# A change to a kernel

A Trainium2 kernel in Tile. Each change is traced through the code before it is run; then its result is given, and at the end why.

## The kernel

This version passes the check below. Parts that the changes do not touch are left out, as marked.

~~~python
from contextlib import ExitStack
from itertools import accumulate
import concourse.bass as bass
import concourse.tile as tile
from concourse import mybir
from concourse.masks import make_identity
from concourse._compat import with_exitstack
FP = mybir.dt.float32
I32 = mybir.dt.int32
BF = mybir.dt.bfloat16
AF = mybir.ActivationFunctionType
ALU = mybir.AluOpType
PSUM = bass.MemoryType.PSUM
P = 128
N = 512
C = 256
NC = N // P
KC = C // P
HID = 512
KH = HID // P
ALPHA = 0.2
EPS = 1e-5
NEG = -(2.0**100)
# ... lines 24 to 28 left out
PACK = P // MHA_DIM
GAT_HEADS = 4
GAT_DIM = C // GAT_HEADS
TERMS = 4
FLOOR = -(2.0**60)
TINY = 1e-30
IN_FLIGHT = 4
CELL = NC * (C + 5)
ROW = N + 10
SMALL = 320
# ... lines 39 to 44 stand in the diff
    def __init__(self, kind, *shape):
        self.kind, self.shape = kind, shape
        self.users = 0
        self.first = self.last = self.slot = None
    @property
    def ap(self):
        flat = Buffer.at[self.kind][self.slot]
        n = 1
        for s in self.shape:
            n *= s
        names = "abcd"[: len(self.shape)]
        return flat[:, :n].rearrange(
            f"p ({' '.join(names)}) -> p {' '.join(names)}", **dict(zip(names, self.shape))
        )
    def __getitem__(self, index):
        return self.ap[index]
    def part(self, first=None, count=1):
        if first is None:
            first, count = 0, self.shape[0]
        return [(self, k) for k in range(first, first + count)]
# ... lines 65 to 68 left out
        return self.ap[index]
    def part(self, *_):
        return [self.key]
# ... lines 72 to 78 stand in the diff
    DRAIN = {"pe": 0.2, "act": 0.0, "dve": 0.0, "pool": 0.03, "sp": 0.0}
    def __init__(self):
# ... lines 81 to 89 stand in the diff
            for w in self.writers.get(k, ()):
                preds[id(w)] = w
        for k in writes:
            for w in self.writers.get(k, ()):
                preds[id(w)] = w
            for r in self.readers.get(k, ()):
                preds[id(r)] = r
        for k in reads:
            self.readers.setdefault(k, []).append(op)
        for k in writes:
            self.writers[k] = [op]
            self.readers[k] = []
        for b in {id(k[0]): k[0] for k in [*reads, *writes] if isinstance(k[0], Buffer)}.values():
            op.buffers.append(b)
            b.users += 1
        op.preds = list(preds.values())
        for p in op.preds:
# ... lines 107 to 116 stand in the diff
        held = {}
        left = {}
        program, held_from, peaks = {}, {}, {}
        count = {}
        for op in self.ops:
            op.at = count[op.graph] = count.get(op.graph, -1) + 1
            for b in op.buffers:
                if b.first is None:
                    b.first = op.at
                b.last = op.at
        for op in self.ops:
            kinds = program.setdefault(
                op.graph, {k: [0] * (count[op.graph] + 2) for k in BUFFERS}
            )
            for b in op.buffers:
                if b.kind in BUFFERS:
                    kinds[b.kind][op.at] += op.at == b.first
                    kinds[b.kind][op.at + 1] -= op.at == b.last
        for op in self.ops:
# ... lines 136 to 195 left out
        waiting = {e: [] for e in engine_free}
        missing = {id(op): len(op.preds) for op in self.ops}
        for op in self.ops:
            if not op.preds:
                waiting[op.engine].append(op)
        placed = []
        while len(placed) < len(self.ops):
            best = None
            for e, ops in waiting.items():
                starts = []
                for op in ops:
                    start = place(op, max(engine_free[e], op.ready), False)
                    if start is not None:
                        starts.append((start, op))
                if starts:
                    now = min(s for s, _ in starts)
                    if best is None or now < best[0]:
                        best = now, e, min((o for s, o in starts if s <= now), key=lambda o: o.due)
            assert best is not None, "no op can go on"
            start, e, op = best
# ... lines 216 to 222 stand in the diff
                    t = op.end + self.HOP
                    if b.kind in BUFFERS:
                        free[b.kind].append((t, b.slot))
                        held[op.graph][b.kind] -= 1
                        held_from[op.graph, b.kind][b.last + 1] += 1
                        peaks.pop((op.graph, b.kind), None)
                    else:
                        psum[b.slot] = t
            left[op.graph] -= 1
            if not left[op.graph]:
                del held[op.graph]
            for s in op.succs:
                s.ready = max(s.ready, op.end + (self.HOP if s.engine != e else 0.0))
                missing[id(s)] -= 1
                if missing[id(s)] == 0:
                    waiting[s.engine].append(s)
# ... lines 239 to 242 left out
def adj_preln_kernel(
# ... lines 244 to 266 left out
    W_3: bass.AP,
    a_3: bass.AP,
    out: bass.AP,
):
    nc = tc.nc
    B = x.shape[0]
    const = ctx.enter_context(tc.tile_pool(name="const", bufs=1))
    ident = const.tile([P, P], FP, name="ident")
    make_identity(nc, ident)
    ident_bf = const.tile([P, P], BF, name="ident_bf")
    nc.vector.tensor_copy(ident_bf, ident)
    ones = const.tile([P, P], FP, name="ones")
    nc.vector.memset(ones, 1.0)
    neg_half = const.tile([P, NC], FP, name="neg_half")
    nc.vector.memset(neg_half, -0.5)
    eps = const.tile([P, NC], FP, name="eps")
    nc.vector.memset(eps, EPS)
    tiny = const.tile([P, NC], FP, name="tiny")
# ... lines 285 to 303 stand in the diff
    self_biasT = const.tile([P, NC, N], BF, name="self_biasT")
    alone = const.tile([P, NC], FP, name="alone")
    mlp1_sb = weights(mlp1_w, "mlp1_sb")
    mlp1_bc = column(mlp1_b, "mlp1_bc")
    fc_sb = weights(W_fc, "fc_sb", TERMS)
    mlp2_sb = weights(mlp2_w, "mlp2_sb")
    mlp2_bc = column(mlp2_b, "mlp2_bc")
    hand_sb = weights(W_hand, "hand_sb", TERMS)
    l1_sb = weights(W_1, "l1_sb", TERMS)
    qkv_sb = weights(w_qkv, "qkv_sb")
    w1_sb = weights(w1, "w1_sb")
    b1_bc = column(b1, "b1_bc")
    w2_sb = weights(w2, "w2_sb")
# ... lines 317 to 391 stand in the diff
    Buffer.at = {
        kind: [work.tile([P, n], FP, name=f"{kind}{k}") for k in range(BUFFERS[kind])]
        for kind, n in (("x", NC * C), ("cell", CELL), ("row", ROW))
    }
    Buffer.at["bank"] = banks
    smalls = [work.tile([P, SMALL], FP, name=f"smalls{k}") for k in range(IN_FLIGHT)]
# ... lines 398 to 403 stand in the diff
        def __init__(self, i):
            self.i = i
            self.small_at = {}
        def small(self, name, *shape):
            n = 1
            for s in shape:
                n *= s
            k = self.i % IN_FLIGHT
            if name not in self.small_at:
                self.small_at[name] = sum(m for _, m in self.small_at.values()), n
            at = self.small_at[name][0]
            flat = smalls[k][:, at : at + n]
            names = "abc"[: len(shape)]
            ap = flat.rearrange(
# ... lines 418 to 429 stand in the diff
            rstd = self.small(f"rstd{n}", NC)
            off = self.small(f"off{n}", NC)
            for c in range(NC):
                def emit(c=c):
                    dve.bn_stats(stats[:, c, :], src[:, c, :])
                    dve.bn_aggr(mv[:, c, :], stats[:, c, :])
                self.op("dve", 0.58, [src.part(c)], [stats, mv], emit)
# ... lines 437 to 451 left out
            for c in range(NC):
                self.op(
                    "act", 0.62, [src.part(c), off, rstd], [xn.part(c)],
                    lambda c=c: act.activation(
                        xn[:, c, :], src[:, c, :], func,
                        bias=off[:, c : c + 1], scale=rstd[:, c : c + 1],
# ... lines 458 to 460 left out
        def transposed(self, src, g=None, b=None):
            t = Buffer("cell", KC, N)
            for k in range(KC):
                tp = Buffer("bank", N)
                def emit(k=k, tp=tp):
                    for c in range(NC):
                        pe.transpose(
                            tp[:, c * P : (c + 1) * P], src[:, c, k * P : (k + 1) * P], ident
                        )
                self.op("pe", 0.54, [src], [tp, t.part(k)], emit)
                def emit(k=k, tp=tp):
                    if g is None:
                        act.activation(t[:, k, :], tp.ap, AF.Copy)
                    else:
                        act.activation(
                            t[:, k, :], tp.ap, AF.Identity,
                            bias=b[:, k : k + 1], scale=g[:, k : k + 1],
                        )
                self.op("act", 0.6 if g is None else 0.78, [tp], [t.part(k)], emit)
            return t
        def channels_first(self, src, w, cols, dst, bias=None):
            nk = w.shape[1]
            for m in range(2 * len(dst)):
                mm = Buffer("bank", N)
# ... lines 485 to 491 stand in the diff
                            start=(k == 0), stop=(k == nk - 1),
                        ),
                    )
                d, i = dst[m // 2], m % 2
                def emit(m=m, mm=mm, d=d, i=i):
                    if bias is None:
                        act.activation(d[:, i, :], mm.ap, AF.Copy)
                    else:
                        act.activation(d[:, i, :], mm.ap, AF.Relu, bias=bias[:, m : m + 1])
                self.op("act", 0.6 if bias is None else 0.69, [mm], [d.part(i)], emit)
        def nodes_first(self, src, w, cols, n, c, mm, dst):
            nk = w.shape[1]
            def emit():
                for k in range(nk):
                    pe.matmul(
                        mm[:, :n],
                        src[k // 2][:, k % 2, c * P : (c + 1) * P],
                        w[:, k, cols : cols + n],
# ... lines 510 to 516 stand in the diff
                for c in range(NC):
                    pe.transpose(bc[:, c * P : (c + 1) * P], col(c).to_broadcast([P, P]), ident)
            self.op("pe", 0.47, [*holder, *after], [bc, *dst], emit)
            return bc
        def row_of(self, holder, col, dst=()):
            r = Buffer("row", N)
            bc = self.rows_ps([holder], col, (), [r, *dst])
            self.op("act", 0.6, [bc], [r], lambda: act.activation(r.ap, bc.ap, AF.Copy))
            return r
        def gat_probabilities(self, holder, term, n, bias=None, biasT=None, own=False, after=()):
            f2_ps = self.rows_ps(holder, lambda c: term(1)[:, c : c + 1], after)
            s = self.small(f"s{n}", NC)
            top = self.small(f"top{n}", NC)
            if bias is None:
                def emit():
                    dve.reduce_max(top[:, :1], f2_ps.ap, axis=mybir.AxisListType.X)
                    dve.tensor_scalar(s.ap, term(0), top[:, :1], None, op0=ALU.add)
                self.op("dve", 1.6, [f2_ps, *holder], [top, s], emit)
# ... lines 535 to 541 stand in the diff
                        ),
                    )
                def emit():
                    if own:
                        dve.tensor_max(top.ap, top.ap, term(1))
                    dve.scalar_tensor_tensor(
                        s.ap, top.ap, FLOOR, term(0), op0=ALU.max, op1=ALU.add
                    )
                self.op("dve", 0.65 if own else 0.5, [top, *holder], [top, s], emit)
            m = self.small(f"m{n}", NC)
            w = self.small(f"w{n}", NC)
            def emit():
                dve.scalar_tensor_tensor(m.ap, s.ap, ALPHA, s.ap, op0=ALU.mult, op1=ALU.max)
                dve.scalar_tensor_tensor(
                    w.ap, term(0), ALPHA, m.ap, op0=ALU.mult, op1=ALU.subtract
                )
            self.op("dve", 0.8, [s, *holder], [m, w], emit)
# ... lines 559 to 567 stand in the diff
                            w_row[:, None, :].to_broadcast([P, 2, N]),
                        ),
                    )
            f1_ps = self.rows_ps(holder, lambda c: term(2)[:, c : c + 1], [w_row])
            for j in range(NC):
                ph, i = p[j // 2], j % 2
                reads = [f1_ps, *holder, w_row if biasT is None else ph.part(i)]
                self.op(
                    "dve", 0.75, reads, [ph.part(i)],
                    lambda j=j, ph=ph, i=i: dve.scalar_tensor_tensor(
                        ph[:, i, :], f1_ps.ap, term(3)[:, j : j + 1],
                        w_row.ap if biasT is None else ph[:, i, :],
                        op0=ALU.max, op1=ALU.add,
# ... lines 581 to 589 left out
        def lonely(self, v, n, y, split):
            add = Buffer("row", 2, n)
            def emit():
                pool.tensor_add(add.ap, v[:, 0:2, :], v[:, 2:4, :])
                pool.tensor_add(add[:, 0, :], add[:, 0, :], add[:, 1, :])
            self.op("pool", 1.94, [v], [add], emit)
            mm = Buffer("bank", N)
            mean = Buffer("row", n)
            self.op(
                "pe", 0.47, [add], [mm, mean],
                lambda: pe.matmul(mm[:, :n], ones, add[:, 0, :], start=True, stop=True),
            )
            self.op(
                "act", 0.39, [mm], [mean],
                lambda: act.activation(mean.ap, mm[:, :n], AF.Copy, scale=1.0 / N),
            )
            def emit():
                h = split
                pool.tensor_mul(
                    y.ap.rearrange("p c (h d) -> p c h d", h=h),
                    mean[:, : n // h * h]
                    .rearrange("p (h d) -> p h d", h=h)[:, None, :, : C // h]
# ... lines 612 to 618 stand in the diff
            self.op(
                "dve", 0.9 if big else 0.51, [parts], [e],
                lambda: dve.tensor_scalar_min(e.ap, y(), 0.0),
# ... lines 622 to 626 left out
            if twice:
                self.op(
                    "act", 1.14 if big else 0.72, [e], [e],
                    lambda: act.activation(e.ap, e.ap, AF.Exp, bias=minus_one),
                )
            self.op(
                "dve", 1.3 if big else 0.8, [e, parts], [parts],
                lambda: dve.scalar_tensor_tensor(
                    y(), e.ap, -1.0, y(), op0=ALU.add, op1=ALU.max
# ... lines 636 to 651 left out
        def attended(self, p, v, y, add):
            w1 = self.W1
            for c in range(NC):
                mm = Buffer("bank", N)
                for js in ((0, 2), (2, 4)) if c < 2 else ((0, 4),):
                    def emit(c=c, mm=mm, js=js):
                        for j in range(*js):
                            pe.matmul(
                                mm[:, :w1],
                                p[j // 2][:, j % 2, c * P : (c + 1) * P],
                                v[:, j, :],
                                start=(j == 0),
                                stop=(j == NC - 1),
                            )
                    halves = p[js[0] // 2 : (js[1] + 1) // 2]
                    reads = [*halves, v, y.part(c)] if add else [*halves, v]
                    to = [] if add else y.part(c)
                    self.op("pe", 0.87 * len(halves) + 0.06, reads, [mm, to], emit)
                rinv = self.small(f"rinv{c}", 1)
                def emit(c=c, mm=mm, rinv=rinv):
                    if add:
                        dve.tensor_max(rinv.ap, mm[:, C + TERMS : w1], tiny[:, :1])
                        dve.reciprocal(rinv.ap, rinv.ap)
                        dve.scalar_tensor_tensor(
                            y[:, c, :], mm[:, :C], rinv.ap, y[:, c, :], op0=ALU.mult, op1=ALU.add
                        )
                    else:
                        dve.reciprocal(rinv.ap, mm[:, C + TERMS : w1])
# ... lines 680 to 685 stand in the diff
            hT = self.transposed(xn)
            r1T = [Buffer("cell", 2, N) for _ in range(KH // 2)]
            self.channels_first([hT], mlp1_sb, 0, r1T, bias=mlp1_bc)
            h1 = [Buffer("cell", 2, HID + TERMS) for _ in range(NC // 2)]
            for at, n in ((C, C + TERMS), (0, C)):
                for c in range(NC):
                    mm = Buffer("bank", N)
                    to = [(h1[c // 2], (c % 2, at))]
                    self.nodes_first(r1T, fc_sb, at, n, c, mm, to)
                    self.op(
                        "act", 0.39, [mm], [to],
                        lambda c=c, at=at, n=n, mm=mm: act.activation(
                            h1[c // 2][:, c % 2, at : at + n], mm[:, :n], AF.Copy
# ... lines 699 to 703 left out
            def emit():
                for i in range(2):
                    act.activation(f[:, 2 * i : 2 * i + 2, :], h1[i][:, :, HID:], AF.Copy)
# ... lines 707 to 719 left out
            def emit():
                for c in range(NC):
                    pe.matmul(
                        rs[:, c : c + 1], sums[:, 0, c * P : (c + 1) * P], ones[:, :1],
                        start=True, stop=True,
                    )
# ... lines 726 to 730 left out
            for m in range(KH):
                mm = Buffer("bank", N)
                y, i = yT[m // 2], m % 2
                for jh in range(2):
                    def emit(m=m, mm=mm, jh=jh):
                        for i in range(2):
                            pe.matmul(
                                mm.ap, h1[jh][:, i, m * P : (m + 1) * P], p[jh][:, i, :],
                                start=(jh + i == 0), stop=(jh + i == 2),
                            )
                    half = left if m < 2 else right
# ... lines 742 to 761 left out
            for g in range(2):
# ... lines 763 to 765 left out
                tp = Buffer("bank", 2, C)
                def emit(g=g, tp=tp):
                    for c in range(2):
                        for k in range(KC):
                            n0 = (2 * g + c) * P
                            pe.transpose(
                                tp[:, c, k * P : (k + 1) * P], r2T[:, k, n0 : n0 + P], ident
                            )
# ... lines 774 to 784 left out
        def add_to_xt(self, y):
            xt = self.xt
# ... lines 787 to 807 left out
        def layer2(self):
            xt = self.xt
# ... lines 810 to 816 left out
            for c in range(0, NC, 2):
# ... lines 818 to 820 left out
                self.op(
                    "act", 0.6, [mm], [v.part(c, 2)],
                    lambda c=c, mm=mm: act.activation(v[:, c : c + 2, :], mm.ap, AF.Copy),
                )
            y = Buffer("cell", NC, C)
            for g in range(KC):
                self.mha(g, qT, kT, v, y)
            self.op("pool", 2.35, [y, xn], [y], lambda: pool.tensor_add(y.ap, y.ap, xn.ap))
            xa = self.normalized(y, AF.Identity, 1)
            xaT = self.transposed(xa, ln1_g_bc, ln1_b_bc)
            h1T = Buffer("cell", KC, N)
            self.channels_first([xaT], w1_sb, 0, [h1T], bias=b1_bc)
            for g in range(2):
                s = slice(2 * g, 2 * g + 2)
                def emit(s=s):
                    pool.tensor_mul(
                        xa[:, s, :], xa[:, s, :], ln1_g_row[:, None, :].to_broadcast([P, 2, C])
                    )
# ... lines 839 to 847 stand in the diff
            )
            z = Buffer("cell", NC, C)
            for c in range(0, NC, 2):
                mm = Buffer("bank", 2, C)
                for i in range(2):
                    self.pair_first(h1T, w2_sb, 0, c + i, mm, i, z.part(c + i))
                self.op(
                    "dve", 0.69, [mm, xa.part(c, 2)], [z.part(c, 2)],
                    lambda c=c, mm=mm: dve.tensor_add(
                        z[:, c : c + 2, :], mm.ap, xa[:, c : c + 2, :]
                    ),
                )
            xb = self.normalized(z, AF.Identity, 0)
# ... lines 861 to 867 stand in the diff
                )
            self.add_to_xt(xb)
        def pair_first(self, src, w, cols, c, mm, i, dst):
            nk = w.shape[1]
            def emit():
                for k in range(nk):
                    pe.matmul(
                        mm[:, i, :],
                        src[:, k, c * P : (c + 1) * P],
                        w[:, k, cols : cols + C],
# ... lines 878 to 884 stand in the diff
            low = self.small(f"lows{g}", NC, PACK)
            sums = self.small(f"sums{g}", NC, PACK)
            rinv = self.small(f"rinvs{g}", NC, PACK)
            for c0 in range(0, NC, 2):
                pT = [Buffer("cell", NC, 2, P) for _ in range(PACK)]
                for c in (c0, c0 + 1):
                    sc = [Buffer("bank", N) for _ in range(PACK)]
                    def emit(c=c, sc=sc):
                        for h, d in enumerate(heads):
                            pe.matmul(
                                sc[h].ap,
                                qT[d, g, c * P : (c + 1) * P],
                                kT[d, g, :],
                                start=True,
                                stop=True,
                            )
                    p = [Buffer("cell", 2, N) for _ in range(PACK // 2)]
                    n = g * NC + c
                    before = [(self, "done", n % 2, h) for h in range(PACK)]
                    reads = [qT.part(g), kT.part(g), before]
                    self.op("pe", 1.2, reads, [*sc, *p], emit)
# ... lines 906 to 912 stand in the diff
                                op0=ALU.add, op1=ALU.min, accum_out=low[:, c, h : h + 1],
                            ),
                        )
                        self.op(
                            "act", 0.9, [half, low], [half, sums],
                            lambda h=h, c=c, p=p: act.activation(
                                p[h // 2][:, h % 2, :], p[h // 2][:, h % 2, :], AF.Exp,
                                scale=-1.0, bias=low[:, c, h : h + 1],
                                accum_out=sums[:, c, h : h + 1],
                            ),
                        )
                        tp = Buffer("bank", NC, P)
                        def emit(h=h, tp=tp, p=p):
                            for j in range(NC):
                                pe.transpose(
                                    tp[:, j, :], p[h // 2][:, h % 2, j * P : (j + 1) * P], ident
                                )
                        done = [(self, "done", n % 2, h)]
                        reads = [half, valued] if c == c0 else [half]
# ... lines 932 to 939 left out
                def emit(acc=acc, pT=pT):
                    for j in range(NC):
                        for h, d in enumerate(heads):
                            pe.matmul(
                                acc[d, :],
                                v[:, j, g * P + d.start : g * P + d.stop],
                                pT[h][:, j, :, :].rearrange("p c i -> p (c i)"),
                                start=(j == 0),
                                stop=(j == NC - 1),
                            )
                reads = [(pT[h], c) for h in range(PACK) for c in (c0, c0 + 1)]
# ... lines 951 to 959 left out
                def emit(r=r, back=back):
                    for i in range(2):
                        pe.transpose(back[:, i, :, :], r[:, i, :], ident)
                self.op("pe", 0.27, [r], [back], emit)
                def emit(c0=c0, back=back):
                    cs = slice(c0, c0 + 2)
                    dve.reciprocal(rinv[:, cs, :], sums[:, cs, :])
                    dve.tensor_mul(
                        y[:, cs, g * P : (g + 1) * P].rearrange("p c (h d) -> p c h d", h=PACK),
                        back.ap,
                        rinv[:, cs, :, None].to_broadcast([P, 2, PACK, MHA_DIM]),
                    )
                self.op("dve", 0.7, [back, sums], [rinv, y], emit)
        W3 = GAT_DIM + 1
        def layer3(self):
# ... lines 975 to 985 left out
                def emit(c=c, mm=mm):
                    act.activation(
                        f[:, c, :, :].rearrange("p t h -> p (t h)"), mm[:, C:n], AF.Copy
                    )
                    act.activation(
                        heads_of(q[:, c, :])[:, :, :GAT_DIM], heads_of(mm[:, :C]), AF.Copy
                    )
                self.op("act", 0.57, [mm], [f, q.part(c)], emit)
            def emit():
                ones_at = q.ap.rearrange("p c (h d) -> p (c h) d", h=GAT_HEADS)
                pool.memset(ones_at[:, :, GAT_DIM:], 1.0)
# ... lines 997 to 999 left out
            after = []
            for h in range(GAT_HEADS):
                p, top = self.gat_probabilities(
                    [f], lambda t, h=h: f[:, :, t, h], h % 2, mask_bias, mask_biasT, False, after
                )
                after = [top]
                first = min(h * w3, GAT_HEADS * w3 - P)
                at = h * w3 - first
                mm = Buffer("bank", NC, P)
                for c in range(NC):
                    def emit(c=c, p=p, mm=mm, first=first):
                        for j in range(NC):
                            pe.matmul(
                                mm[:, c, :],
                                p[j // 2][:, j % 2, c * P : (c + 1) * P],
                                q[:, j, first : first + P],
                                start=(j == 0),
                                stop=(j == NC - 1),
                            )
                    self.op("pe", 1.02, [q, y.part(c), *p], [mm], emit)
                rinv = self.small(f"rinvh{h % 2}", NC, 1)
                def emit(h=h, mm=mm, rinv=rinv, at=at):
                    hs = slice(h * GAT_DIM, (h + 1) * GAT_DIM)
                    dve.tensor_max(rinv.ap, mm[:, :, at + GAT_DIM : at + w3], tiny[:, :, None])
                    dve.reciprocal(rinv.ap, rinv.ap)
                    for c in range(NC):
                        dve.scalar_tensor_tensor(
                            y[:, c, hs], mm[:, c, at : at + GAT_DIM], rinv[:, c, :], y[:, c, hs],
                            op0=ALU.mult, op1=ALU.add,
                        )
                self.op("dve", 1.45, [mm, y], [rinv, y], emit)
            self.elu_to_xt(y)
# ... lines 1032 to 1043 stand in the diff
    behind = {}
    for op in plan.order():
        traced = len(block.instructions)
        op.emit()
        for ins in block.instructions[traced:]:
            if ins.engine in behind:
                tc.add_manual_dep(
                    ins,
                    behind[ins.engine],
# ... lines 1053 to 1057 left out
            behind[ins.engine] = ins.name
_INS = [
    "x", "adj",
# ... lines 1061 to 1090 left out
~~~

## The check

Each version is built for the chip and then run in the instruction-level simulator with its race detector on. The run must end, and the outputs must be finite and agree with the reference within bounds. A version can fail by a data race, a semaphore race, a deadlock, NaN or inf, wrong values, a read of memory that it has not written, or a refusal by the build. The simulator fills memory that was never written with NaN and refuses most reads of bytes that still belong to an earlier tile. Tile gives a tile its slot at its first write; tiles of one tag take their slots in the order in which the code first writes them, while other ready work may be reordered; a deadlock over slots is found when the kernel is built. The race detector takes semaphore waits and drains, with what follows from them, as order. Queue order serves between TensorE's matmuls and transposes, except in the row-tile case below; on another engine it does not order a compute instruction's write after an earlier compute instruction's read, whatever the distance. It also counts as data races, when nothing orders them, two engines on one PSUM bank and 32-partition quadrant, reads included; two matmuls from different row tiles of one tiling mode into one bank and quadrant; and two Pool instructions in which different Q7 cores both read or both write the same 16 partitions, the cores being counted from each operand's start partition. A wait on an engine's compute instruction covers its earlier compute instructions. Most reads of SBUF or PSUM bytes last written under another tensor's name are refused, padding included.

## Change 1, to the kernel above

~~~diff
--- before.py
+++ after.py
@@ -39,6 +39,7 @@
 BUFFERS = {"x": IN_FLIGHT, "cell": 28, "row": 9}
 BANKS = 8
 PERIOD = 100.0
+CLOSE = 0.3
 class Buffer:
     GRAIN = 128
     at = {}
@@ -72,7 +73,7 @@
 class Op:
     __slots__ = (
         "engine", "length", "emit", "buffers", "preds", "succs", "tail", "due", "ready", "end",
-        "graph", "at",
+        "graph", "at", "lag",
     )
 class Plan:
     HOP = 0.05
@@ -81,9 +82,9 @@
         self.ops = []
         self.writers = {}
         self.readers = {}
-    def add(self, graph, engine, length, reads, writes, emit):
+    def add(self, graph, engine, length, reads, writes, emit, lag):
         op = Op()
-        op.engine, op.length, op.emit, op.graph = engine, length, emit, graph
+        op.engine, op.length, op.emit, op.graph, op.lag = engine, length, emit, graph, lag
         op.buffers, op.succs, op.ready = [], [], 0.0
         preds = {}
         for k in reads:
@@ -107,10 +108,12 @@
             p.succs.append(op)
         self.ops.append(op)
     def order(self):
+        last = self.ops[-1].graph - IN_FLIGHT + 1
         for op in reversed(self.ops):
             after = max((s.tail for s in op.succs if s.graph == op.graph), default=0.0)
-            op.tail = op.length + self.HOP + after
-            op.due = op.graph * PERIOD - op.tail
+            op.tail = op.length + op.lag + self.HOP + after
+            late = max(op.graph - last, 0)
+            op.due = (op.graph - late + CLOSE * late) * PERIOD - op.tail
         engine_free = {e: 0.0 for e in self.DRAIN}
         free = {kind: [(0.0, i) for i in range(n)] for kind, n in BUFFERS.items()}
         psum = [0.0] * BANKS
@@ -216,7 +219,7 @@
             waiting[e].remove(op)
             place(op, start, True)
             engine_free[e] = start + op.length
-            op.end = engine_free[e] + self.DRAIN[e]
+            op.end = engine_free[e] + self.DRAIN[e] + op.lag
             for b in op.buffers:
                 b.users -= 1
                 if b.users == 0:
@@ -285,19 +288,22 @@
     nc.vector.memset(tiny, TINY)
     minus_one = const.tile([P, 1], FP, name="minus_one")
     nc.vector.memset(minus_one, -1.0)
+    loaded = {}
     def weights(w, name, extra=0):
         k, f = w.shape
         t = const.tile([P, k // P, f + extra], FP, name=name)
-        nc.sync.dma_start(t[:, :, :f], w.rearrange("(k p) f -> p k f", p=P))
+        loaded[name] = t[:, :, :f], w.rearrange("(k p) f -> p k f", p=P)
         return t
     def column(v, name):
         t = const.tile([P, v.shape[0] // P], FP, name=name)
         nc.scalar.dma_start(t, v.rearrange("(k p) -> p k", p=P))
         return t
-    def on_all_partitions(v, pool, name):
+    def on_all_partitions(v):
         n = v.shape[0]
-        t = pool.tile([P, n], FP, name=name)
-        nc.scalar.dma_start(t, bass.AP(tensor=v.tensor, offset=v.offset, ap=[[0, P], [1, n]]))
+        return bass.AP(tensor=v.tensor, offset=v.offset, ap=[[0, P], [1, n]])
+    def row(v, name):
+        t = const.tile([P, v.shape[0]], FP, name=name)
+        loaded[name] = t, on_all_partitions(v)
         return t
     mask_bias = const.tile([P, NC, N], BF, name="mask_bias")
     mask_biasT = const.tile([P, NC, N], BF, name="mask_biasT")
@@ -317,75 +323,13 @@
     l3_sb = weights(W_3, "l3_sb", TERMS * GAT_HEADS)
     ln1_g_bc = column(ln1_g, "ln1_g_bc")
     ln1_b_bc = column(ln1_b, "ln1_b_bc")
-    ln1_g_row = on_all_partitions(ln1_g, const, "ln1_g_row")
-    ln1_b_row = on_all_partitions(ln1_b, const, "ln1_b_row")
-    ln2_g_row = on_all_partitions(ln2_g, const, "ln2_g_row")
-    ln2_b_row = on_all_partitions(ln2_b, const, "ln2_b_row")
-    with tc.tile_pool(name="setup", bufs=1) as setup:
-        b2_row = on_all_partitions(b2, setup, "b2_row")
-        nc.vector.tensor_add(ln1_b_row, ln1_b_row, b2_row)
-        adj_sb = setup.tile([P, NC, N], I32, name="adj_sb")
-        nc.sync.dma_start(adj_sb, adj.rearrange("(c p) j -> p c j", p=P))
-        nc.vector.tensor_scalar(mask_bias, adj_sb, 0.0, NEG, op0=ALU.is_le, op1=ALU.mult)
-        self_bias = setup.tile([P, NC, N], BF, name="self_bias")
-        nc.vector.tensor_copy(self_bias, mask_bias)
-        off_diag = setup.tile([P, P], FP, name="off_diag")
-        nc.vector.tensor_scalar(off_diag, ident, -1.0, 1.0, op0=ALU.mult, op1=ALU.add)
-        for c in range(NC):
-            d = slice(c * P, (c + 1) * P)
-            nc.vector.tensor_mul(self_bias[:, c, d], self_bias[:, c, d], off_diag)
-        top = setup.tile([P, NC], FP, name="top")
-        nc.vector.reduce_max(top, mask_bias, axis=mybir.AxisListType.X)
-        nc.vector.tensor_scalar(alone, top, 0.0, None, op0=ALU.is_lt)
-        with tc.tile_pool(name="setup_ps", bufs=2, space=PSUM) as setup_ps:
-            for bias, biasT in ((mask_bias, mask_biasT), (self_bias, self_biasT)):
-                for j in range(NC):
-                    tp = setup_ps.tile([P, N], BF, name="tp")
-                    for c in range(NC):
-                        nc.tensor.transpose(
-                            tp[:, c * P : (c + 1) * P], bias[:, c, j * P : (j + 1) * P], ident_bf
-                        )
-                    nc.vector.tensor_copy(biasT[:, j, :], tp)
-        scratch = setup.tile([P, HID], FP, name="scratch")
-        def through(w, a_row, dst):
-            n = a_row.shape[-1]
-            nc.vector.tensor_tensor_reduce(
-                scratch[:, :n], w, a_row, 1.0, 0.0, op0=ALU.mult, op1=ALU.add, accum_out=dst
-            )
-        for w_sb, a, f, name in (
-            (fc_sb, a_fc, HID, "a_fc_row"),
-            (hand_sb, a_hand, C, "a_hand_row"),
-            (l1_sb, a_1, C, "a_1_row"),
-        ):
-            row = on_all_partitions(a.rearrange("n one -> (n one)"), setup, name)
-            for k in range(w_sb.shape[1]):
-                for s in range(2):
-                    through(
-                        w_sb[:, k, :f],
-                        row[:, s * f : (s + 1) * f],
-                        w_sb[:, k, f + s : f + s + 1],
-                    )
-            for s, b in ((0, 1.0 - ALPHA), (1, ALPHA - 1.0)):
-                nc.vector.tensor_scalar_mul(
-                    w_sb[:, :, f + 2 + s], w_sb[:, :, f + s], b
-                )
-        row = on_all_partitions(a_3, setup, "a_3_row")
-        for k in range(KC):
-            for s in range(2):
-                for h in range(GAT_HEADS):
-                    at = C + s * GAT_HEADS + h
-                    through(
-                        l3_sb[:, k, h * GAT_DIM : (h + 1) * GAT_DIM],
-                        row[:, s * GAT_DIM : (s + 1) * GAT_DIM],
-                        l3_sb[:, k, at : at + 1],
-                    )
-        for s, b in ((0, 1.0 - ALPHA), (1, ALPHA - 1.0)):
-            at = C + s * GAT_HEADS
-            nc.vector.tensor_scalar_mul(
-                l3_sb[:, :, at + 2 * GAT_HEADS : at + 3 * GAT_HEADS],
-                l3_sb[:, :, at : at + GAT_HEADS],
-                b,
-            )
+    ln1_g_row = row(ln1_g, "ln1_g_row")
+    ln1_b_row = row(ln1_b, "ln1_b_row")
+    ln2_g_row = row(ln2_g, "ln2_g_row")
+    ln2_b_row = row(ln2_b, "ln2_b_row")
+    off_diag = const.tile([P, P], BF, name="off_diag")
+    nc.vector.tensor_scalar(off_diag, ident, -1.0, 1.0, op0=ALU.mult, op1=ALU.add)
+    none = const.tile([P, NC], FP, name="none")
     work = ctx.enter_context(tc.tile_pool(name="work", bufs=1))
     ps = ctx.enter_context(tc.tile_pool(name="ps", bufs=1, space=PSUM))
     banks = [ps.tile([P, N], FP, name=f"bank{k}") for k in range(BANKS)]
@@ -398,6 +342,12 @@
     masked = work.tile([P, N], FP, name="masked")
     pe, act, dve, pool = nc.tensor, nc.scalar, nc.vector, nc.gpsimd
     plan = Plan()
+    def held(what, which):
+        return [(what, which)]
+    def weight(w):
+        return held("w", w.name)
+    def terms(w):
+        return held("terms", w.name)
     x_v = x.rearrange("b (c p) f -> b p c f", p=P)
     out_v = out.rearrange("b (c p) f -> b p c f", p=P)
     class Graph:
@@ -418,12 +368,12 @@
                 f"p ({' '.join(names)}) -> p {' '.join(names)}", **dict(zip(names, shape))
             )
             return Small(ap, (k, name))
-        def op(self, engine, length, reads, writes, emit):
+        def op(self, engine, length, reads, writes, emit, lag=0.0):
             keys = [
                 [k for item in group for k in (item if isinstance(item, list) else item.part())]
                 for group in (reads, writes)
             ]
-            plan.add(self.i, engine, length, *keys, emit)
+            plan.add(self.i, engine, length, *keys, emit, lag)
         def normalized(self, src, func, n):
             stats = self.small(f"stats{n}", NC, nc.vector.BN_STATS_DIM)
             mv = self.small(f"mv{n}", NC, nc.vector.BN_AGGR_DIM)
@@ -485,7 +435,7 @@
                 for k in range(nk):
                     s, i = src[k // 2], k % 2
                     self.op(
-                        "pe", 0.92, [s.part(i)] if k else src,
+                        "pe", 0.92, [s.part(i)] if k else [*src, weight(w)],
                         [mm] if k else [mm, dst[m // 2].part(m % 2)],
                         lambda k=k, s=s, i=i, m=m, mm=mm: pe.matmul(
                             mm.ap, w[:, k, cols + m * P : cols + (m + 1) * P], s[:, i, :],
@@ -510,7 +460,7 @@
                         start=(k == 0),
                         stop=(k == nk - 1),
                     )
-            self.op("pe", 0.435 * nk, src, [mm, dst], emit)
+            self.op("pe", 0.435 * nk, [*src, weight(w), terms(w)], [mm, dst], emit)
         def rows_ps(self, holder, col, after=(), dst=()):
             bc = Buffer("bank", N)
             def emit():
@@ -535,7 +485,7 @@
             else:
                 for c in range(NC):
                     self.op(
-                        "dve", 0.79, [f2_ps], [top],
+                        "dve", 0.79, [f2_ps, held("mask", c)], [top],
                         lambda c=c: dve.tensor_tensor_reduce(
                             masked, f2_ps.ap, bias[:, c, :], 1.0, LOWEST,
                             op0=ALU.add, op1=ALU.max, accum_out=top[:, c : c + 1],
@@ -559,9 +509,11 @@
             p = [Buffer("cell", 2, N) for _ in range(2)]
             w_row = self.row_of(w, lambda c: w[:, c : c + 1], p)
             if biasT is not None:
+                def bias_key(half):
+                    return [("selfT" if own else "maskT", 2 * half + i) for i in range(2)]
                 for half in range(2):
                     self.op(
-                        "pool", 2.17, [w_row], [p[half]],
+                        "pool", 2.17, [w_row, bias_key(half)], [p[half]],
                         lambda half=half: pool.tensor_add(
                             p[half].ap,
                             biasT[:, 2 * half : 2 * half + 2, :],
@@ -612,7 +564,7 @@
                     .to_broadcast([P, NC, h, C // h]),
                     alone[:, :, None, None].to_broadcast([P, NC, h, C // h]),
                 )
-            self.op("pool", 1.89, [mean], [y], emit)
+            self.op("pool", 1.89, [mean, held("alone", 0)], [y], emit)
         def elu(self, y, parts, shape, twice=False):
             e = Buffer("cell", *shape)
             big = shape[0] * shape[1] > N
@@ -680,6 +632,115 @@
                         dve.tensor_mul(y[:, c, :], mm[:, :C], rinv.ap.to_broadcast([P, C]))
                 reads = [mm, y.part(c)] if add else [mm]
                 self.op("dve", 0.81 if add else 0.6, reads, [rinv, y.part(c)], emit)
+        def load(self, dst, src, writes, kbytes):
+            self.op(
+                "sp", 0.2 + kbytes / 190.0, [], writes,
+                lambda: nc.sync.dma_start(dst(), src), lag=2.0,
+            )
+        def share(self):
+            for name, (t, src) in loaded.items():
+                n = t.shape[1] if len(t.shape) == 2 else t.shape[1] * t.shape[2]
+                self.load(lambda t=t: t, src, [held("w", name)], n / 2)
+            b2_row = Buffer("row", C)
+            self.load(lambda: b2_row.ap, on_all_partitions(b2), [b2_row], C / 2)
+            self.op(
+                "pool", 0.4, [b2_row], [held("w", "ln1_b_row")],
+                lambda: pool.tensor_add(ln1_b_row, ln1_b_row, b2_row.ap),
+            )
+            adj_v = adj.rearrange("(c p) j -> c p j", p=P)
+            for c in range(NC):
+                a = Buffer("row", N)
+                self.load(lambda a=a: a.ap.bitcast(I32), adj_v[c], [a], N / 2)
+                self.op(
+                    "dve", 0.5, [a], [held("mask", c)],
+                    lambda c=c, a=a: dve.tensor_scalar(
+                        mask_bias[:, c, :], a.ap.bitcast(I32), 0.0, NEG,
+                        op0=ALU.is_le, op1=ALU.mult,
+                    ),
+                )
+                self.op(
+                    "dve", 0.7, [held("mask", c)], [held("none", 0)],
+                    lambda c=c: dve.reduce_max(
+                        none[:, c : c + 1], mask_bias[:, c, :], axis=mybir.AxisListType.X
+                    ),
+                )
+            self.op(
+                "dve", 0.17, [held("none", 0)], [held("alone", 0)],
+                lambda: dve.tensor_scalar(alone, none, 0.0, None, op0=ALU.is_lt),
+            )
+            for j in range(NC):
+                tp = Buffer("bank", N)
+                d = slice(j * P, (j + 1) * P)
+                def emit(tp=tp, d=d):
+                    for c in range(NC):
+                        pe.transpose(
+                            tp.ap.bitcast(BF)[:, c * P : (c + 1) * P],
+                            mask_bias[:, c, d],
+                            ident_bf,
+                        )
+                self.op("pe", 0.4, [[held("mask", c)[0] for c in range(NC)]], [tp], emit)
+                self.op(
+                    "act", 0.6, [tp], [held("maskT", j)],
+                    lambda j=j, tp=tp: act.activation(
+                        mask_biasT[:, j, :], tp.ap.bitcast(BF)[:, :N], AF.Copy
+                    ),
+                )
+                def emit(j=j, d=d):
+                    pool.tensor_copy(self_biasT[:, j, :], mask_biasT[:, j, :])
+                    pool.tensor_mul(self_biasT[:, j, d], self_biasT[:, j, d], off_diag)
+                self.op("pool", 1.0, [held("maskT", j)], [held("selfT", j)], emit)
+            def through(w, a_row, dst):
+                n = a_row.shape[-1]
+                dve.tensor_tensor_reduce(
+                    masked[:, :n], w, a_row, 1.0, 0.0, op0=ALU.mult, op1=ALU.add, accum_out=dst
+                )
+            for w_sb, a, f, name in (
+                (fc_sb, a_fc, HID, "fc_sb"),
+                (hand_sb, a_hand, C, "hand_sb"),
+                (l1_sb, a_1, C, "l1_sb"),
+            ):
+                a_row = Buffer("cell", 2 * f)
+                self.load(
+                    lambda a_row=a_row: a_row.ap,
+                    on_all_partitions(a.rearrange("n one -> (n one)")), [a_row], f,
+                )
+                for k in range(w_sb.shape[1]):
+                    def emit(w_sb=w_sb, a_row=a_row, f=f, k=k):
+                        for s in range(2):
+                            through(
+                                w_sb[:, k, :f],
+                                a_row[:, s * f : (s + 1) * f],
+                                w_sb[:, k, f + s : f + s + 1],
+                            )
+                    reads = [a_row, held("w", name)]
+                    self.op("dve", 2 * (0.25 + f / 960), reads, [held("terms", name)], emit)
+                def emit(w_sb=w_sb, f=f):
+                    for s, b in ((0, 1.0 - ALPHA), (1, ALPHA - 1.0)):
+                        dve.tensor_scalar_mul(w_sb[:, :, f + 2 + s], w_sb[:, :, f + s], b)
+                self.op("dve", 0.35, [held("terms", name)], [held("terms", name)], emit)
+            a_row = Buffer("row", 2 * GAT_DIM)
+            self.load(lambda: a_row.ap, on_all_partitions(a_3), [a_row], GAT_DIM)
+            for k in range(KC):
+                def emit(k=k):
+                    for s in range(2):
+                        for h in range(GAT_HEADS):
+                            at = C + s * GAT_HEADS + h
+                            through(
+                                l3_sb[:, k, h * GAT_DIM : (h + 1) * GAT_DIM],
+                                a_row[:, s * GAT_DIM : (s + 1) * GAT_DIM],
+                                l3_sb[:, k, at : at + 1],
+                            )
+                reads = [a_row, held("w", "l3_sb")]
+                self.op("dve", 2.4, reads, [held("terms", "l3_sb")], emit)
+            def emit():
+                for s, b in ((0, 1.0 - ALPHA), (1, ALPHA - 1.0)):
+                    at = C + s * GAT_HEADS
+                    dve.tensor_scalar_mul(
+                        l3_sb[:, :, at + 2 * GAT_HEADS : at + 3 * GAT_HEADS],
+                        l3_sb[:, :, at : at + GAT_HEADS],
+                        b,
+                    )
+            self.op("dve", 0.35, [held("terms", "l3_sb")], [held("terms", "l3_sb")], emit)
         def layer0(self):
             xt = self.xt
             xn = self.normalized(xt, AF.Relu, 0)
@@ -839,9 +900,10 @@
                     pool.tensor_add(
                         xa[:, s, :], xa[:, s, :], ln1_b_row[:, None, :].to_broadcast([P, 2, C])
                     )
-                self.op("pool", 2.86, [xa.part(2 * g, 2)], [xa.part(2 * g, 2)], emit)
-            self.op(
-                "pool", 2.35, [xt], [xt],
+                rows = held("w", "ln1_g_row") + held("w", "ln1_b_row")
+                self.op("pool", 2.86, [xa.part(2 * g, 2), rows], [xa.part(2 * g, 2)], emit)
+            self.op(
+                "pool", 2.35, [xt, held("w", "ln2_b_row")], [xt],
                 lambda: pool.tensor_add(
                     xt.ap, xt.ap, ln2_b_row[:, None, :].to_broadcast([P, NC, C])
                 ),
@@ -861,7 +923,7 @@
             for g in range(2):
                 s = slice(2 * g, 2 * g + 2)
                 self.op(
-                    "pool", 1.29, [xb.part(2 * g, 2)], [xb.part(2 * g, 2)],
+                    "pool", 1.29, [xb.part(2 * g, 2), held("w", "ln2_g_row")], [xb.part(2 * g, 2)],
                     lambda s=s: pool.tensor_mul(
                         xb[:, s, :], xb[:, s, :], ln2_g_row[:, None, :].to_broadcast([P, 2, C])
                     ),
@@ -878,7 +940,7 @@
                         start=(k == 0),
                         stop=(k == nk - 1),
                     )
-            self.op("pe", 0.435 * nk + 0.07, [src], [mm.part(i), dst], emit)
+            self.op("pe", 0.435 * nk + 0.07, [src, weight(w)], [mm.part(i), dst], emit)
         def mha(self, g, qT, kT, v, y):
             heads = [slice(h * MHA_DIM, (h + 1) * MHA_DIM) for h in range(PACK)]
             valued = [(self, "valued")]
@@ -906,7 +968,7 @@
                     for h in range(PACK):
                         half = p[h // 2].part(h % 2)
                         self.op(
-                            "dve", 0.83, [sc[h]], [half, low],
+                            "dve", 0.83, [sc[h], held("mask", c)], [half, low],
                             lambda h=h, c=c, sc=sc, p=p: dve.tensor_tensor_reduce(
                                 p[h // 2][:, h % 2, :], sc[h].ap, mask_bias[:, c, :],
                                 -MHA_SCALE, HIGHEST,
@@ -1032,12 +1094,14 @@
         def build(self):
             self.xt = Buffer("x", NC, C)
             xt, i = self.xt, self.i
-            self.op("sp", 4.0, [], [xt], lambda: nc.sync.dma_start(xt.ap, x_v[i]))
+            self.load(lambda: xt.ap, x_v[i], [xt], NC * C / 2)
+            if i == 0:
+                self.share()
             self.layer0()
             self.layer1()
             self.layer2()
             self.layer3()
-            self.op("sp", 3.0, [xt], [], lambda: nc.sync.dma_start(out_v[i], xt.ap))
+            self.op("sp", 2.7, [xt], [], lambda: nc.sync.dma_start(out_v[i], xt.ap))
     for i in range(B):
         Graph(i).build()
     block = nc.cur_bb.bb
~~~

### Trace

1. Hunks in order.
- `CLOSE = 0.3`, the `lag` slot, `Plan.add(..., lag)`, `order()` and `op.end`: these change planning times only.
- `weights` and the new `row` record `loaded[name]` without a DMA. `on_all_partitions` returns an AP.
- The `setup` and `setup_ps` pools go. New const tiles are `off_diag` (now BF) and `none`.
- `held`, `weight` and `terms` are new plan keys. `Graph.op` gains `lag`.
- New read keys go on `channels_first`, `nodes_first`, the masked reduce, the `biasT` Pool add and `lonely`.
- `load` and `share` move the setup work into the plan, on "row", "cell" and "bank" Buffers and on `masked`.
- New read keys go on the layer2 row ops, `pair_first` and `mha`.
- `build` calls `share()` for graph 0.

2. What the plan controls. `plan.order()` fixes the trace order, and Tile derives its waits from the accesses in that order. A reader traced before its writer reads unwritten or unfinished data, so each moved write needs a key on its readers. The removed pools took their release waits with them. The new scratch lives in `work` and `ps` tiles, whose pools stay open to the end.

3. Weights. Each is written by `load(..., [held("w", name)])`. Do `w.name` and `name` agree? If `w.name` carried a suffix, `weight(w)` would find no writer. The printed lines do not decide this, so no verdict rests on it. With equal names, `channels_first` reads the key at k=0, and k=1..nk-1 chain on `mm`. `nodes_first` and `pair_first` read it directly. The callers in layer1 and layer3 are left out.

4. Terms. For `fc_sb`, k=0..3 write columns 512 and 513, and the last op writes 514 and 515. Every one writes `held("terms", name)`, so they chain write after write. `nodes_first` reads `terms(w)`, whose last writer is the scaling op. For `l3_sb`, `at` runs 256..263 and the scaled columns 264..271, inside 256+16=272. The `a_row` for `fc_sb` needs 1024 floats, and `CELL = 4*261 = 1044` holds it. The l3 `a_row` needs 128 of `ROW = 522`. The lambda at the l3 load binds `a_row` late, and that is the last assignment of the name, so it gets the right Buffer. All indices fit.

5. `ln1_b_row`. The load writes `("w","ln1_b_row")`. The Pool add writes the same key, so it follows the load, and it reads `[b2_row]`. Layer2 reads the key after both. All operands start at partition 0, so each Q7 core stays on its own 16 partitions.

6. Masks. The load writes `a.ap.bitcast(I32)` and the DVE op reads the same view of the same tile. `none[:, c]` is written for c=0..3 under one chained key, and `alone` reads the last writer. `lonely` reads `held("alone", 0)`. `mha` and the masked reduce read `held("mask", c)`. `bias_key(half)` covers j=2·half and 2·half+1. The old `self_bias` was transposed after its diagonal was zeroed. Zeroing the diagonal after the transpose gives the same matrix. `off_diag` holds 0 and 1, which are exact in bf16.

7. `masked` as scratch has no key. All its printed writers are on DVE. Tile sees the write-after-write on the tile in trace order and orders it itself. The value is never read in the printed lines.

8. The bf16 transposes into an fp32 bank. The output is `tp.ap.bitcast(BF)[:, c*128:(c+1)*128]`. The view is [128, 1024] bf16. The writes for c=0..3 cover bytes 0..1023 in 256-byte aligned runs of even length. The Trainium skill's page "PSUM — Partial Sum Buffer" states that transposes write the input dtype uncast and that such aligned pairs land at their own addresses. The ScalarE copy reads `[:, :512]`, the same bytes 0..1023, under the same bank name. The read is legal at element alignment, and its output goes to SBUF. Later fp32 groups in that bank open with `start=True` or are transposes. Tile serializes PE and ACT on one bank tile. The operands pass this reading.

9. Slots: can the planner stall? Each `share` Buffer is first touched by its load or transpose and released by its last reader. In program order graph 0 holds at most one row, one cell and one bank at a time during `share`. The loads have no preds, so all of them wait at time 0, including the x loads of later graphs, as before. `place` and its peak check are left out. Five early rows plus `b2_row` are 6 of 9, and three cells are 3 of 28. Their readers need only loads that hold no Buffer, so all of them drain. The mask transposes read only the four DVE ops. No cycle appears.

10. The manual queue chain. `behind` ties each instruction to the previous one on its engine in plan order. That order is topological for keyed dependences, since an op waits until `missing` reaches 0. The instructions traced before the plan (`ident`, `off_diag`, the `column` DMAs on the scalar queue) depend on no plan op. An SP load that reuses a slot waits on accesses traced earlier, so the waits point backwards and cannot close a loop.

11. `last = ops[-1].graph - IN_FLIGHT + 1`. For B=8 this gives last=4. Graph 5 has due (4+0.3)·100 and graph 7 has (4+0.9)·100. Does closer spacing let graph 7 overrun graph 3 on `smalls[3]`? The keys `(k, name)` are shared across graphs, so the write-after-read edges from graph 3 hold whatever the priority. The `lag` only delays `ready` and the slot release in the model.

12. Space. The const pool gains `none` (16 B) and `off_diag` (256 B) per partition, plus padding. The `work` pool is about 28·4176 + 9·2088 + 4·4096 + 4·1280 + 2048 = 159,272 B. The printed weights add bytes of which some shapes are left out, so the total cannot be formed. The growth is under 1 KiB.

13. Unkeyed readers. `mask_bias`, `mask_biasT` and `alone` might also be read in left-out lines of layer0 and layer1. Those lines do not appear, and every printed reader of a moved write carries its key.

14. Weighing. No printed line shows a certain fault. The open possibilities, in order, are a build refusal over the bitcast PSUM view or the small SBUF growth, then a read traced before its load through a key mismatch or an unseen reader. The riskiest new access is the ScalarE read of `tp.ap.bitcast(BF)[:, :N]`, closed by the four transposes that fill exactly those bytes and by `[tp]` in its reads. The forecast is a pass.

Verdict before the run: it passes the check (chance of passing: 66 in 100).

### Result

The version read memory that it had not written, or went out of bounds.

~~~text
RuntimeError: Attempt to read data for sbuf tensor mlp1_sb_79 (id: 17) accessed memory that's uninitialized
~~~

## Trying a fix

Step 3 left this open: the message names `mlp1_sb_79`, where the load's key uses `"mlp1_sb"`. A suffixed `w.name` leaves `weight(w)` and `terms(w)` without writers. Both sides must derive keys from the tile; the row readers' literals and `share`'s term keys must change alike, or they would then mismatch.

~~~diff
--- before.py
+++ after.py
@@ -293,5 +293,5 @@
         k, f = w.shape
         t = const.tile([P, k // P, f + extra], FP, name=name)
-        loaded[name] = t[:, :, :f], w.rearrange("(k p) f -> p k f", p=P)
+        loaded[name] = t, t[:, :, :f], w.rearrange("(k p) f -> p k f", p=P)
         return t
     def column(v, name):
@@ -304,5 +304,5 @@
     def row(v, name):
         t = const.tile([P, v.shape[0]], FP, name=name)
-        loaded[name] = t, on_all_partitions(v)
+        loaded[name] = t, t, on_all_partitions(v)
         return t
     mask_bias = const.tile([P, NC, N], BF, name="mask_bias")
@@ -639,11 +639,11 @@
             )
         def share(self):
-            for name, (t, src) in loaded.items():
-                n = t.shape[1] if len(t.shape) == 2 else t.shape[1] * t.shape[2]
-                self.load(lambda t=t: t, src, [held("w", name)], n / 2)
+            for t, dst, src in loaded.values():
+                n = dst.shape[1] if len(dst.shape) == 2 else dst.shape[1] * dst.shape[2]
+                self.load(lambda dst=dst: dst, src, [weight(t)], n / 2)
             b2_row = Buffer("row", C)
             self.load(lambda: b2_row.ap, on_all_partitions(b2), [b2_row], C / 2)
             self.op(
-                "pool", 0.4, [b2_row], [held("w", "ln1_b_row")],
+                "pool", 0.4, [b2_row], [weight(ln1_b_row)],
                 lambda: pool.tensor_add(ln1_b_row, ln1_b_row, b2_row.ap),
             )
@@ -695,8 +695,8 @@
                     masked[:, :n], w, a_row, 1.0, 0.0, op0=ALU.mult, op1=ALU.add, accum_out=dst
                 )
-            for w_sb, a, f, name in (
-                (fc_sb, a_fc, HID, "fc_sb"),
-                (hand_sb, a_hand, C, "hand_sb"),
-                (l1_sb, a_1, C, "l1_sb"),
+            for w_sb, a, f in (
+                (fc_sb, a_fc, HID),
+                (hand_sb, a_hand, C),
+                (l1_sb, a_1, C),
             ):
                 a_row = Buffer("cell", 2 * f)
@@ -713,10 +713,10 @@
                                 w_sb[:, k, f + s : f + s + 1],
                             )
-                    reads = [a_row, held("w", name)]
-                    self.op("dve", 2 * (0.25 + f / 960), reads, [held("terms", name)], emit)
+                    reads = [a_row, weight(w_sb)]
+                    self.op("dve", 2 * (0.25 + f / 960), reads, [terms(w_sb)], emit)
                 def emit(w_sb=w_sb, f=f):
                     for s, b in ((0, 1.0 - ALPHA), (1, ALPHA - 1.0)):
                         dve.tensor_scalar_mul(w_sb[:, :, f + 2 + s], w_sb[:, :, f + s], b)
-                self.op("dve", 0.35, [held("terms", name)], [held("terms", name)], emit)
+                self.op("dve", 0.35, [terms(w_sb)], [terms(w_sb)], emit)
             a_row = Buffer("row", 2 * GAT_DIM)
             self.load(lambda: a_row.ap, on_all_partitions(a_3), [a_row], GAT_DIM)
@@ -731,6 +731,6 @@
                                 l3_sb[:, k, at : at + 1],
                             )
-                reads = [a_row, held("w", "l3_sb")]
-                self.op("dve", 2.4, reads, [held("terms", "l3_sb")], emit)
+                reads = [a_row, weight(l3_sb)]
+                self.op("dve", 2.4, reads, [terms(l3_sb)], emit)
             def emit():
                 for s, b in ((0, 1.0 - ALPHA), (1, ALPHA - 1.0)):
@@ -741,5 +741,5 @@
                         b,
                     )
-            self.op("dve", 0.35, [held("terms", "l3_sb")], [held("terms", "l3_sb")], emit)
+            self.op("dve", 0.35, [terms(l3_sb)], [terms(l3_sb)], emit)
         def layer0(self):
             xt = self.xt
@@ -901,8 +901,8 @@
                         xa[:, s, :], xa[:, s, :], ln1_b_row[:, None, :].to_broadcast([P, 2, C])
                     )
-                rows = held("w", "ln1_g_row") + held("w", "ln1_b_row")
+                rows = weight(ln1_g_row) + weight(ln1_b_row)
                 self.op("pool", 2.86, [xa.part(2 * g, 2), rows], [xa.part(2 * g, 2)], emit)
             self.op(
-                "pool", 2.35, [xt, held("w", "ln2_b_row")], [xt],
+                "pool", 2.35, [xt, weight(ln2_b_row)], [xt],
                 lambda: pool.tensor_add(
                     xt.ap, xt.ap, ln2_b_row[:, None, :].to_broadcast([P, NC, C])
@@ -924,5 +924,5 @@
                 s = slice(2 * g, 2 * g + 2)
                 self.op(
-                    "pool", 1.29, [xb.part(2 * g, 2), held("w", "ln2_g_row")], [xb.part(2 * g, 2)],
+                    "pool", 1.29, [xb.part(2 * g, 2), weight(ln2_g_row)], [xb.part(2 * g, 2)],
                     lambda s=s: pool.tensor_mul(
                         xb[:, s, :], xb[:, s, :], ln2_g_row[:, None, :].to_broadcast([P, 2, C])
~~~

Writers and readers now call the same `weight` or `terms` on the same tile while the plan is built, so a suffix no longer separates them. The new edges run from earlier ops to later ones and add no storage. They do change the plan's order, so a slot stall, an unkeyed reader in a left-out line, or trouble at the bf16 bank view may still show. These weigh less than the repaired fault. Chance of passing: 74 in 100.

The patched version passed the check.

The pass confirms that the mismatched keys caused the fault; the patched version was not run on a chip. The patch cures it, adds only the edges that the change meant, and gives up none of it. "Both sides must derive keys from the tile" is false: `weight` and `terms` alone could map each tile back to its `name=` string. No hunk was tested alone.

## Why change 1 failed

The deciding rule is in the code: for a key that an op reads, `Plan.add` takes predecessors only from `self.writers.get(k, ())`, and an unknown key silently yields none. `plan.order()` may then emit a matmul before its `dma_start`, and Tile sees no earlier writer to wait for. Before the change `weights` issued the load ahead of every plan op. A chip would multiply stale SBUF bytes as weights (not run).

The trace in hindsight. Step 3 raised the fault and dropped it: "The printed lines do not decide this, so no verdict rests on it." A verdict did rest on it, since the rest of step 3, the `terms(w)` claim of step 4, step 13 and the forecast assumed the match.

The printed code showed two sources for one key, the writers' literals and the readers' `w.name`, and no line made them equal. Every matmul's weight read therefore stood unclosed. That read, not the bitcast bank, was the riskiest access in step 14, and 66 was too high.

Step 4 is false for the failing version in saying that the last writer of `terms(w)` "is the scaling op": that op wrote a key built from a literal. Step 13's "carries its key" fails the same way. Step 11 is also false in saying that `lag` "only delays `ready` and the slot release": `order()` adds `op.lag` to `op.tail`, which sets `op.due`, so it changes which ready op is picked too. The counts in steps 9, 11 and 12 hold, with B=8 assumed.

To carry over. When a change moves loads into a planner that orders work by keys and ignores unknown ones, check that writer and reader build each key from the same value. A key taken from a tile's `.name` does not count as matched to the string passed as `name=` until a line shows it.
